# A change to a kernel

A Trainium2 kernel in Tile for eight cores. Each change is traced through the code before it is run; then its result is given, and at the end why.

## The inputs

From the reference program:

~~~python
kernel_name = 'mk_sandwich_d1_jaxref_r4_6f7050'
~~~

The reference program's inputs, by name, type and shape, before any split over the cores:

~~~text
L0_attn_x: bfloat16 [2, 2048, 256]
L0_attn_w_qkv: bfloat16 [256, 768]
L0_attn_w_proj: bfloat16 [256, 256]
L0_attn_q_gamma: bfloat16 [16]
L0_attn_q_beta: bfloat16 [16]
L0_attn_k_gamma: bfloat16 [16]
L0_attn_k_beta: bfloat16 [16]
L0_ffn_router_w: bfloat16 [8, 256]
L0_ffn_experts_bias: bfloat16 [8]
L0_ffn_w1: bfloat16 [8, 256, 512]
L0_ffn_w3: bfloat16 [8, 256, 512]
L0_ffn_w2: bfloat16 [8, 512, 256]
L0_ffn_sw1: bfloat16 [1, 256, 512]
L0_ffn_sw3: bfloat16 [1, 256, 512]
L0_ffn_sw2: bfloat16 [1, 512, 256]
~~~

## The kernel

This version passes the check below.

~~~python
import concourse.bass as bass
import concourse.tile as tile
from concourse import mybir
from concourse.masks import make_identity
from collections import defaultdict
from contextlib import ExitStack
F32 = mybir.dt.float32
BF = mybir.dt.bfloat16
HF = mybir.dt.float16
U32 = mybir.dt.uint32
I32 = mybir.dt.int32
ALU = mybir.AluOpType
ACTF = mybir.ActivationFunctionType
AX = mybir.AxisListType
ET = mybir.EngineType
EPS = 1e-5
P = 128
NB = 4
NT = 16
H = 16
D = 16
C = 256
E = 9
HID = 512
RSQRT_MAGIC = float(0x5F3759DF)
SAFE = 80.0
def input_shard_spec():
    return {"L0_attn_x": ("core_a", None, None)}
def kernel(tc, ins, outs):
    nc = tc.nc
    out = outs[0]
    x = ins["L0_attn_x"]
    V, S, G, PE, SY = nc.vector, nc.scalar, nc.gpsimd, nc.tensor, nc.sync
    with ExitStack() as ctx:
        const = ctx.enter_context(tc.sbuf_pool(name="const", bufs=1))
        work = ctx.enter_context(tc.sbuf_pool(name="work", bufs=2))
        small = ctx.enter_context(tc.sbuf_pool(name="small", bufs=4))
        ptp = ctx.enter_context(tc.sbuf_pool(name="ptp", bufs=4))
        pss = ctx.enter_context(tc.psum_pool(name="pss", bufs=2))
        psa = ctx.enter_context(tc.psum_pool(name="psa", bufs=1))
        psx = ctx.enter_context(tc.psum_pool(name="psx", bufs=3))
        pid = SY.partition_id()
        gq = const.tile([P, D], BF, name="gq")
        bq = const.tile([P, D], BF, name="bq")
        gk = const.tile([P, D], BF, name="gk")
        wqkv = const.tile([P, 2, 768], BF, name="wqkv")
        S.dma_start(out=wqkv[:], in_=ins["L0_attn_w_qkv"][:, :].rearrange("(c p) n -> p c n", p=P))
        S.dma_start(out=gq[:], in_=ins["L0_attn_q_gamma"][:].partition_broadcast(P))
        S.dma_start(out=bq[:], in_=ins["L0_attn_q_beta"][:].partition_broadcast(P))
        S.dma_start(out=gk[:], in_=ins["L0_attn_k_gamma"][:].partition_broadcast(P))
        xt = []
        for j in range(4):
            t = const.tile([P, 4, C], BF, name=f"x{j}")
            off = ((pid + j) % 4) * 512
            SY.dma_start(out=t[:], in_=x[0, bass.ds(off, 512), :].rearrange("(p n) d -> p n d", n=4))
            xt.append(t)
        ident = const.tile([P, P], BF, name="ident")
        make_identity(nc, ident[:])
        identh = const.tile([P, P], HF, name="identh")
        V.tensor_copy(identh[:], ident[:])
        KT = const.tile([P, 4, 2048], HF, name="KT")
        QT = const.tile([P, 4, 512], HF, name="QT")
        VA = const.tile([P, NT, H, D + 1], HF, name="VA")
        shift = const.tile([P, NB, H], HF, name="shift")
        kaug = [const.tile([P, H, 32], HF, name=f"kaug{i}") for i in range(4)]
        qaug = const.tile([P, H, 32], HF, name="qaug")
        nhalf = const.tile([P, 1], F32, name="nhalf")
        G.memset(nhalf[:], -0.5)
        for t in kaug + [qaug]:
            G.memset(t[:].bitcast(U32), 0)
        for t in kaug:
            G.memset(t[:, :, D], 1.0)
        G.memset(VA[:, :, :, D], 1.0)
        iota8 = const.tile([P, 8], F32, name="iota8")
        G.iota(iota8[:], [[1, 8]], base=0, channel_multiplier=0, allow_small_or_imprecise_dtypes=True)
        ebias = const.tile([P, 8], BF, name="ebias")
        rw = const.tile([8, C], BF, name="rw")
        rwT = const.tile([P, 2, 8], HF, name="rwT")
        wp = const.tile([P, 2, C], BF, name="wp")
        w1 = const.tile([P, E, 2, HID], BF, name="w1")
        w3 = const.tile([P, E, 2, HID], BF, name="w3")
        w2 = const.tile([P, E, 4, C], BF, name="w2")
        SY.dma_start(out=wp[:], in_=ins["L0_attn_w_proj"][:, :].rearrange("(c p) n -> p c n", p=P))
        SY.dma_start(out=ebias[:], in_=ins["L0_ffn_experts_bias"][:].partition_broadcast(P))
        SY.dma_start(out=rw[:], in_=ins["L0_ffn_router_w"][:, :])
        for e in [8] + list(range(8)):
            if e == 8:
                a, b, c = ins["L0_ffn_sw1"][0, :, :], ins["L0_ffn_sw3"][0, :, :], ins["L0_ffn_sw2"][0, :, :]
            else:
                a, b, c = ins["L0_ffn_w1"][e, :, :], ins["L0_ffn_w3"][e, :, :], ins["L0_ffn_w2"][e, :, :]
            SY.dma_start(out=w1[:, e], in_=a.rearrange("(c p) h -> p c h", p=P))
            SY.dma_start(out=w3[:, e], in_=b.rearrange("(c p) h -> p c h", p=P))
            SY.dma_start(out=w2[:, e], in_=c.rearrange("(k p) d -> p k d", p=P))
        wc = const.tile([P, 2, 768], HF, name="wc")
        def centre(lo):
            src = wqkv[:, :, lo:lo + 256].rearrange("p c (h d) -> p c h d", d=D)
            mw = small.tile([P, 2, H], F32, name="mw")
            V.tensor_reduce(mw[:], src, AX.X, ALU.add)
            for c in range(2):
                V.scalar_tensor_tensor(wc[:, c, lo:lo + 256].rearrange("p (h d) -> p h d", d=D),
                                       mw[:, c].unsqueeze(2).broadcast_to([P, H, D]), -1.0 / D, src[:, c],
                                       ALU.mult, ALU.add)
        qa = const.tile([P, D], F32, name="qa")
        qb = const.tile([P, D], F32, name="qb")
        flag = const.tile([P, 1], I32, name="flag")
        def q_affine():
            V.scalar_tensor_tensor(qa[:], gq[:], 0.25, gk[:], ALU.mult, ALU.mult)
            V.scalar_tensor_tensor(qb[:], bq[:], 0.25, gk[:], ALU.mult, ALU.mult)
            am = small.tile([P, 1], F32, name="am")
            V.tensor_reduce(am[:], qa[:], AX.X, ALU.max, apply_absolute_value=True)
            bm = small.tile([P, 1], F32, name="bm")
            V.tensor_reduce(bm[:], qb[:], AX.X, ALU.add, apply_absolute_value=True)
            mb = small.tile([P, 1], F32, name="mb")
            V.tensor_scalar(mb[:], am[:], 4.0, bm[:], ALU.mult, ALU.add)
            V.tensor_scalar(flag[:], mb[:], SAFE / 8.0, None, ALU.is_gt)
            V.tensor_scalar(shift[:].rearrange("p n h -> p (n h)"), mb[:].broadcast_to([P, NB * H]), -4.0, None, ALU.mult)
        def rsqrt(dst, v, shape):
            y = small.tile(shape, F32, name="ry")
            V.tensor_scalar(y[:].bitcast(I32), v.bitcast(I32), -0.5, RSQRT_MAGIC, ALU.mult, ALU.add)
            for it in range(2):
                a = small.tile(shape, F32, name="ra")
                V.scalar_tensor_tensor(a[:], y[:], -0.5, y[:], ALU.mult, ALU.mult)
                V.tensor_tensor(a[:], a[:], v, ALU.mult)
                y2 = small.tile(shape, F32, name="ry")
                V.scalar_tensor_tensor(dst if it == 1 else y2[:], a[:], 1.5, y[:], ALU.add, ALU.mult)
                y = y2
        xh = {}
        def norm(tbs):
            k = len(tbs)
            mv = small.tile([P, k, 2], F32, name=f"xmv{k}")
            for i, tb in enumerate(tbs):
                st = small.tile([P, 6], F32, name="st")
                V.bn_stats(st[:], xt[tb // 4][:, tb % 4, :])
                V.bn_aggr(mv[:, i, :], st[:])
            ve = small.tile([P, k], F32, name=f"xve{k}")
            V.tensor_scalar(ve[:], mv[:, :, 1], EPS, None, ALU.add)
            rs = small.tile([P, k], F32, name=f"xrs{k}")
            G.tensor_tensor(rs[:], ve[:], nhalf[:].broadcast_to([P, k]), ALU.pow)
            for i, tb in enumerate(tbs):
                if i % 2 == 0:
                    xh[tb // 2] = work.tile([P, 2, C], HF, name="xh", bufs=4)
                V.tensor_scalar(xh[tb // 2][:, i % 2, :], xt[tb // 4][:, tb % 4, :], mv[:, i, 0:1], rs[:, i:i + 1],
                                ALU.subtract, ALU.mult)
        xTs, kin, kss, kau = {}, {}, {}, {}
        def stA(pr):
            px = psx.tile([P, 2, 2, P], HF, name="x")
            for i in range(2):
                for c in range(2):
                    PE.transpose(px[:, c, i, :], xh[pr][:, i, c * P:(c + 1) * P], identh[:])
            xT = const.tile([P, 2, 2, P], HF, name=f"xTo{pr}") if pr < 2 else work.tile([P, 2, 2, P], HF, name="xT")
            V.tensor_copy(xT[:], px[:])
            xTs[pr] = xT
        def stB(pr, i):
            xT = xTs[pr]
            t = psx.tile([P, 512], F32, name="x")
            for c in range(2):
                PE.matmul(t[:], lhsT=xT[:, c, i, :], rhs=wc[:, c, 256:768], start=c == 0, stop=c == 1)
            if i == 0:
                kin[pr] = work.tile([P, 2, C], HF, name="kin")
                kss[pr] = small.tile([P, 2, H], F32, name="kss")
            S.copy(kin[pr][:, i, :], t[:, :C])
            S.copy(VA[:, 2 * pr + i, :, :D], t[:, C:].rearrange("p (h d) -> p h d", d=D))
            sq = work.tile([P, C], HF, name="sq")
            G.tensor_tensor(sq[:], kin[pr][:, i, :], kin[pr][:, i, :], ALU.mult)
            V.tensor_reduce(kss[pr][:, i, :], sq[:].rearrange("p (h d) -> p h d", d=D), AX.X, ALU.add)
            if i == 1:
                knorm(pr)
        def knorm(pr, eng=None):
            v = small.tile([P, 2, H], F32, name="kv")
            V.tensor_scalar(v[:], kss[pr][:], 1.0 / D, EPS, ALU.mult, ALU.add)
            rs = small.tile([P, 2, H], F32, name="krs")
            rsqrt(rs[:], v[:], [P, 2, H])
            kau[pr] = kaug[2 * (pr % 2):2 * (pr % 2) + 2]
            for i in range(2):
                (eng or G).tensor_tensor(kau[pr][i][:, :, :D], kin[pr][:, i, :].rearrange("p (h d) -> p h d", d=D),
                                         rs[:, i, :].unsqueeze(2).broadcast_to([P, H, D]), ALU.mult)
        def stC(pr):
            pt = psx.tile([P, 4, 2, P], HF, name="x")
            for i in range(2):
                for g in range(4):
                    PE.transpose(pt[:, g, i, :], kau[pr][i][:, 4 * g:4 * g + 4, :].rearrange("p h d -> p (h d)"), identh[:])
            V.tensor_copy(KT[:, :, pr * 256:(pr + 1) * 256].rearrange("p g (i t) -> p g i t", i=2), pt[:])
        def stQ(n):
            xT, i = xTs[n // 2], n % 2
            pq = psx.tile([P, 512], F32, name="x")
            for c in range(2):
                PE.matmul(pq[:, :C], lhsT=xT[:, c, i, :], rhs=wc[:, c, :256], start=c == 0, stop=c == 1)
            sq = work.tile([P, C], F32, name="sqq")
            S.activation(sq[:], pq[:, :C], ACTF.Square)
            q1 = work.tile([P, H, D], F32, name="q1")
            V.tensor_tensor(q1[:], pq[:, :C].rearrange("p (h d) -> p h d", d=D),
                            qa[:].unsqueeze(1).broadcast_to([P, H, D]), ALU.mult)
            ss = small.tile([P, H], F32, name="ssq")
            V.tensor_reduce(ss[:], sq[:].rearrange("p (h d) -> p h d", d=D), AX.X, ALU.add)
            vq = small.tile([P, H], F32, name="vq")
            V.tensor_scalar(vq[:], ss[:], 1.0 / D, EPS, ALU.mult, ALU.add)
            rq = small.tile([P, H], F32, name="rq")
            rsqrt(rq[:], vq[:], [P, H])
            V.tensor_tensor(q1[:], q1[:], rq[:].unsqueeze(2).broadcast_to([P, H, D]), ALU.mult)
            V.tensor_tensor(qaug[:, :, :D], q1[:], qb[:].unsqueeze(1).broadcast_to([P, H, D]), ALU.add)
            V.tensor_copy(qaug[:, :, D], shift[:, n, :])
        def stQT(n):
            pt = psx.tile([P, 4, P], HF, name="x")
            for g in range(4):
                PE.transpose(pt[:, g, :], qaug[:, 4 * g:4 * g + 4, :].rearrange("p h d -> p (h d)"), identh[:])
            V.tensor_copy(QT[:, :, n * P:(n + 1) * P], pt[:])
        avs, pts = {}, {}
        def qk(i):
            n, tb, p = i // 32, (i // 2) % 16, i % 2
            s = pss.tile([P, 1024], F32, name="s")
            for g in range(4):
                for b in range(2):
                    r = 2 * p + b
                    PE.matmul(s[:, b * 512 + g * P:b * 512 + (g + 1) * P],
                              lhsT=KT[32 * r:32 * r + 32, g, tb * P:(tb + 1) * P],
                              rhs=QT[32 * r:32 * r + 32, g, n * P:(n + 1) * P], start=True, stop=True)
            return s
        def av(i):
            pt = pts.pop(i)
            n, tb, p = i // 32, (i // 2) % 16, i % 2
            if i % 32 == 0:
                avs[n] = psa.tile([P, H, D + 1], F32, name="av")
            a = avs[n]
            for b in range(2):
                for g in range(4):
                    h = 4 * g + 2 * p + b
                    PE.matmul(a[:, h, :], lhsT=pt[:, b * 512 + g * P:b * 512 + (g + 1) * P],
                              rhs=VA[:, tb, h, :], start=(i % 32 == 0 and b == 0 and g == 0),
                              stop=(tb == NT - 1), skip_group_check=True)
        def ln_stats(src):
            st = small.tile([P, 6], F32, name="lst")
            V.bn_stats(st[:], src)
            mv = small.tile([P, 2], F32, name="lmv")
            V.bn_aggr(mv[:], st[:])
            ve = small.tile([P, 1], F32, name="ve")
            V.tensor_scalar(ve[:], mv[:, 1:2], EPS, None, ALU.add)
            rs = small.tile([P, 1], F32, name="lrs")
            G.tensor_tensor(rs[:], ve[:], nhalf[:], ALU.pow)
            return mv, rs
        blk = defaultdict(dict)
        def h_out(n):
            B, a = blk[n], avs[n]
            rec = small.tile([P, H], F32, name="rec")
            V.reciprocal(rec[:], a[:, :, D])
            B["o"] = work.tile([P, H, D], HF, name="o")
            V.tensor_tensor(B["o"][:], a[:, :, :D], rec[:].unsqueeze(2).broadcast_to([P, H, D]), ALU.mult)
        def h_oT(n):
            B = blk[n]
            po = psx.tile([P, 2, P], HF, name="x")
            for c in range(2):
                PE.transpose(po[:, c, :], B["o"][:, 8 * c:8 * c + 8, :].rearrange("p h d -> p (h d)"), identh[:])
            B["oT"] = work.tile([P, 2, P], HF, name="oT")
            V.tensor_copy(B["oT"][:], po[:])
        def h_proj(n):
            B = blk[n]
            pp = psx.tile([P, 512], F32, name="x")
            for c in range(2):
                PE.matmul(pp[:, :C], lhsT=B["oT"][:, c, :], rhs=wp[:, c, :], start=c == 0, stop=c == 1)
            mv, rs = ln_stats(pp[:, :C])
            t = work.tile([P, C], F32, name="t")
            V.tensor_scalar(t[:], pp[:, :C], mv[:, 0:1], rs[:], ALU.subtract, ALU.mult)
            x1 = work.tile([P, C], F32, name="x1", bufs=3)
            V.tensor_tensor(x1[:], t[:], xt[0][:, n, :], ALU.add)
            mv, rs = ln_stats(x1[:])
            xn = work.tile([P, C], HF, name="xn")
            V.tensor_scalar(xn[:], x1[:], mv[:, 0:1], rs[:], ALU.subtract, ALU.mult)
            B["x1"], B["xn"] = x1, xn
        def h_xT(n):
            B = blk[n]
            px = psx.tile([P, 2, P], HF, name="x")
            for c in range(2):
                PE.transpose(px[:, c, :], B["xn"][:, c * P:(c + 1) * P], identh[:])
            B["xT"] = work.tile([P, 2, P], HF, name="x2T")
            V.tensor_copy(B["xT"][:], px[:])
        def h_router(n):
            B = blk[n]
            pl = psx.tile([P, 512], F32, name="x")
            for i in range(2):
                PE.matmul(pl[:, :8], lhsT=B["xT"][:, i, :], rhs=rwT[:, i, :], start=i == 0, stop=i == 1)
            lg = small.tile([P, 8], F32, name="lg")
            V.tensor_tensor(lg[:], pl[:, :8], ebias[:], ALU.add)
            mx = small.tile([P, 8], F32, name="mx")
            V.max(mx[:], lg[:])
            ix = small.tile([P, 8], U32, name="ix")
            V.max_index(ix[:], mx[:], lg[:])
            dl = small.tile([P, 1], F32, name="dl")
            V.tensor_tensor(dl[:], mx[:, 0:1], mx[:, 1:2], ALU.subtract)
            ixf = small.tile([P, 2], F32, name="ixf")
            V.tensor_copy(ixf[:], ix[:, 0:2])
            B["dl"], B["ixf"] = dl, ixf
        def h_weights(n):
            B = blk[n]
            th0 = small.tile([P, 1], F32, name="th0")
            S.activation(th0[:], B["dl"][:], ACTF.Tanh, scale=0.5)
            wa = small.tile([P, 1], F32, name="wa")
            V.tensor_scalar(wa[:], th0[:], 1.0, 0.25, ALU.add, ALU.mult)
            wb = small.tile([P, 1], F32, name="wb")
            V.tensor_scalar(wb[:], wa[:], -1.0, 0.5, ALU.mult, ALU.add)
            cw1 = small.tile([P, 8], F32, name="cw1")
            V.tensor_scalar(cw1[:], iota8[:], B["ixf"][:, 0:1], wa[:], ALU.is_equal, ALU.mult)
            cw2 = small.tile([P, 8], F32, name="cw2")
            V.tensor_scalar(cw2[:], iota8[:], B["ixf"][:, 1:2], wb[:], ALU.is_equal, ALU.mult)
            B["cw"] = small.tile([P, 8], F32, name="cw")
            V.tensor_tensor(B["cw"][:], cw1[:], cw2[:], ALU.add)
        order = [8] + list(range(8))
        def m_half(n, ei, half, silu):
            B, e = blk[n], order[ei]
            gu = psx.tile([P, 2, 2, P], F32, name="x")
            for wi, w in enumerate((w1, w3)):
                for k in range(2):
                    hb = 2 * half + k
                    for c in range(2):
                        PE.matmul(gu[:, wi, k, :], lhsT=w[:, e, c, hb * P:(hb + 1) * P], rhs=B["xT"][:, c, :],
                                  start=c == 0, stop=c == 1)
            if half == 0:
                B["h", ei] = work.tile([P, 4, P], BF, name="h", bufs=3)
            h = B["h", ei][:, 2 * half:2 * half + 2, :]
            th = work.tile([P, 2, P], F32, name="th", bufs=3)
            if silu:
                S.activation(th[:], gu[:, 0], ACTF.Silu)
                V.scalar_tensor_tensor(h, th[:], 2.0, gu[:, 1], ALU.mult, ALU.mult)
            else:
                S.activation(th[:], gu[:, 0], ACTF.Tanh, scale=0.5)
                sg = work.tile([P, 2, P], F32, name="sg", bufs=3)
                V.scalar_tensor_tensor(sg[:], th[:], 1.0, gu[:, 0], ALU.add, ALU.mult)
                V.tensor_tensor(h, sg[:], gu[:, 1], ALU.mult)
        def m_down(n, ei):
            B, e = blk[n], order[ei]
            h = B.pop(("h", ei))
            py = psx.tile([P, 512], F32, name="x")
            for k in range(4):
                PE.matmul(py[:, :C], lhsT=h[:, k, :], rhs=w2[:, e, k, :], start=k == 0, stop=k == 3)
            if ei == 0:
                B["acc"] = work.tile([P, C], F32, name="acc")
                V.tensor_scalar(B["acc"][:], py[:, :C], 0.5, None, ALU.mult)
            else:
                V.scalar_tensor_tensor(B["acc"][:], py[:, :C], B["cw"][:, e:e + 1], B["acc"][:], ALU.mult, ALU.add)
        def m_final(n):
            B = blk[n]
            mv, rs = ln_stats(B["acc"][:])
            t = work.tile([P, C], F32, name="t")
            V.tensor_scalar(t[:], B["acc"][:], mv[:, 0:1], rs[:], ALU.subtract, ALU.mult)
            mine = work.tile([P, C], BF, name="mine")
            V.tensor_tensor(mine[:], t[:], B["x1"][:], ALU.add)
            every = work.tile([P, 8, C], BF, name="every", bufs=4)
            with tc.collective(replica_groups=[list(range(8))], shared_outs=[every[:]], sems=1) as cc:
                (recv,) = cc.sems
                cc.remote_dma_broadcast_einops(every[:], mine[:], remote_sem=recv, repeat="R p f -> S p R f")
                cc.wait_inc(recv, 16, acquire=[every[:]])
            SY.dma_start(out=out[:, :, :].flatten().rearrange("(r p n d) -> n p r d", r=8, p=P, n=4)[n], in_=every[:])
        def router_w():
            prw = psx.tile([P, 2, 8], BF, name="x")
            for c in range(2):
                PE.transpose(prw[:, c, :], rw[:, c * P:(c + 1) * P], ident[:8, :8])
            V.tensor_copy(rwT[:], prw[:])
        def true_max():
            G.memset(shift[:], 0.0)
            for j in range(4):
                norm([4 * j + i for i in range(4)])
                for pr in (2 * j, 2 * j + 1):
                    stA(pr)
                    stB(pr, 0)
                    stB(pr, 1)
                    stC(pr)
            for n in range(NB):
                stQ(n)
                stQT(n)
            mxs = const.tile([P, NB, H, 2], F32, name="mxs")
            for n in range(NB):
                for h in range(H):
                    g, r = h // 4, h % 4
                    for c in range(2):
                        s = pss.tile([P, 1024], F32, name="s")
                        for k in range(2):
                            lo = c * 1024 + k * 512
                            PE.matmul(s[:, k * 512:(k + 1) * 512], lhsT=QT[32 * r:32 * r + 32, g, n * P:(n + 1) * P],
                                      rhs=KT[32 * r:32 * r + 32, g, lo:lo + 512], start=True, stop=True)
                        V.tensor_reduce(mxs[:, n, h, c:c + 1], s[:], AX.X, ALU.max)
            mx1 = const.tile([P, NB, H], F32, name="mx1")
            V.tensor_reduce(mx1[:], mxs[:], AX.X, ALU.max)
            V.tensor_scalar(shift[:], mx1[:], -1.0, None, ALU.mult)
        total = NB * 32
        with tc.manual_schedule(engines={ET.PE, ET.Activation}):
            q_affine()
            centre(256)
            S.copy(wc[:, :, 512:], wqkv[:, :, 512:])
            centre(0)
            far = nc.values_load(flag[0:1, 0:1], engines=(ET.PE, ET.Activation, ET.DVE, ET.Pool), min_val=0, max_val=1)
            with tc.If(far > 0):
                true_max()
            norm([0, 1])
            stA(0)
            stB(0, 0)
            stB(0, 1)
            stQ(0)
            norm([2, 3])
            stA(1)
            stB(1, 0)
            stB(1, 1)
            norm([4, 5, 6, 7])
            stA(2)
            stQT(0)
            stC(0)
            side = defaultdict(list)
            def at(step, f, *a):
                side[step].append(lambda: f(*a))
            at(0, stB, 2, 0)
            at(1, stC, 1)
            at(1, stB, 2, 1)
            at(2, stA, 3)
            at(4, stC, 2)
            for m in range(3, 8):
                if m % 2 == 0:
                    at(max(0, 4 * m - 18), norm, [2 * m + i for i in range(4)])
                if m > 3:
                    at(4 * m - 12, stA, m)
                at(4 * m - 9, stB, m, 0)
                at(4 * m - 8, stB, m, 1)
                at(4 * m - 3, stC, m)
            at(24, router_w)
            for n, st in ((1, 22), (2, 48), (3, 80)):
                at(st, stQ, n)
                at(st + 6, stQT, n)
            end = 0
            for n in range(NB):
                b = 32 * (n + 1)
                at(b, h_out, n)
                at(b + 1, h_oT, n)
                at(b + 2, h_proj, n)
                at(b + 8, h_xT, n)
                at(b + 9, h_router, n)
                at(b + 11, h_weights, n)
                for k in range(18):
                    st = b + 10 + (k * 32 // 18 if n < NB - 1 else k)
                    at(st, m_half, n, k // 2, k % 2, st >= total)
                    if k % 2 == 1:
                        at(st + 2, m_down, n, k // 2)
                at(st + 3, m_final, n)
                end = max(end, st + 4)
            s_next = qk(0)
            ready = []
            for i in range(end):
                if i < total:
                    s_cur = s_next
                    if i + 1 < total:
                        s_next = qk(i + 1)
                    pts[i] = ptp.tile([P, 1024], BF, name="pt")
                    S.activation(pts[i][:], s_cur[:], ACTF.Exp)
                while ready and (ready[0] % 32 or i >= ready[0] + 2):
                    av(ready.pop(0))
                if i < total:
                    ready.append(i)
                    if i % 32 == 31 and i == total - 1:
                        while ready:
                            av(ready.pop(0))
                for f in side[i]:
                    f()
~~~

## The check

Each version is built for the chip and then run in the instruction-level simulator with its race detector on. The run must end, and the outputs must be finite and agree with the reference within bounds. A version can fail by a data race, a semaphore race, a deadlock, NaN or inf, wrong values, a read of memory that it has not written, or a refusal by the build. The simulator fills memory that was never written with NaN and refuses most reads of bytes that still belong to an earlier tile. Tile gives a tile its slot at its first write; tiles of one tag take their slots in the order in which the code first writes them, while other ready work may be reordered; a deadlock over slots is found when the kernel is built. The race detector takes semaphore waits and drains, with what follows from them, as order. Queue order serves between TensorE's matmuls and transposes, except in the row-tile case below; on another engine it does not order a compute instruction's write after an earlier compute instruction's read, whatever the distance. It also counts as data races, when nothing orders them, two engines on one PSUM bank and 32-partition quadrant, reads included; two matmuls from different row tiles of one tiling mode into one bank and quadrant; and two Pool instructions in which different Q7 cores both read or both write the same 16 partitions, the cores being counted from each operand's start partition. A wait on an engine's compute instruction covers its earlier compute instructions. Most reads of SBUF or PSUM bytes last written under another tensor's name are refused, padding included.

## Change 1, to the kernel above

~~~diff
--- before.py
+++ after.py
@@ -44,10 +44,10 @@
         bq = const.tile([P, D], BF, name="bq")
         gk = const.tile([P, D], BF, name="gk")
         wqkv = const.tile([P, 2, 768], BF, name="wqkv")
-        S.dma_start(out=wqkv[:], in_=ins["L0_attn_w_qkv"][:, :].rearrange("(c p) n -> p c n", p=P))
         S.dma_start(out=gq[:], in_=ins["L0_attn_q_gamma"][:].partition_broadcast(P))
         S.dma_start(out=bq[:], in_=ins["L0_attn_q_beta"][:].partition_broadcast(P))
         S.dma_start(out=gk[:], in_=ins["L0_attn_k_gamma"][:].partition_broadcast(P))
+        S.dma_start(out=wqkv[:], in_=ins["L0_attn_w_qkv"][:, :].rearrange("(c p) n -> p c n", p=P))
         xt = []
         for j in range(4):
             t = const.tile([P, 4, C], BF, name=f"x{j}")
@@ -57,7 +57,6 @@
         ident = const.tile([P, P], BF, name="ident")
         make_identity(nc, ident[:])
         identh = const.tile([P, P], HF, name="identh")
-        V.tensor_copy(identh[:], ident[:])
         KT = const.tile([P, 4, 2048], HF, name="KT")
         QT = const.tile([P, 4, 512], HF, name="QT")
         VA = const.tile([P, NT, H, D + 1], HF, name="VA")
@@ -91,11 +90,14 @@
             SY.dma_start(out=w1[:, e], in_=a.rearrange("(c p) h -> p c h", p=P))
             SY.dma_start(out=w3[:, e], in_=b.rearrange("(c p) h -> p c h", p=P))
             SY.dma_start(out=w2[:, e], in_=c.rearrange("(k p) d -> p k d", p=P))
-        wc = const.tile([P, 2, 768], HF, name="wc")
+        wcs = {k: const.tile([P, 2, 768], HF, name=k + "wc") for k in ("", "f")}
+        pf = [""]
         def centre(lo):
+            wc = wcs[pf[0]]
             src = wqkv[:, :, lo:lo + 256].rearrange("p c (h d) -> p c h d", d=D)
             mw = small.tile([P, 2, H], F32, name="mw")
             V.tensor_reduce(mw[:], src, AX.X, ALU.add)
+            yield
             for c in range(2):
                 V.scalar_tensor_tensor(wc[:, c, lo:lo + 256].rearrange("p (h d) -> p h d", d=D),
                                        mw[:, c].unsqueeze(2).broadcast_to([P, H, D]), -1.0 / D, src[:, c],
@@ -121,9 +123,8 @@
                 a = small.tile(shape, F32, name="ra")
                 V.scalar_tensor_tensor(a[:], y[:], -0.5, y[:], ALU.mult, ALU.mult)
                 V.tensor_tensor(a[:], a[:], v, ALU.mult)
-                y2 = small.tile(shape, F32, name="ry")
-                V.scalar_tensor_tensor(dst if it == 1 else y2[:], a[:], 1.5, y[:], ALU.add, ALU.mult)
-                y = y2
+                last, y = y, None if it else small.tile(shape, F32, name="ry")
+                V.scalar_tensor_tensor(dst if it else y[:], a[:], 1.5, last[:], ALU.add, ALU.mult)
         xh = {}
         def norm(tbs):
             k = len(tbs)
@@ -136,9 +137,10 @@
             V.tensor_scalar(ve[:], mv[:, :, 1], EPS, None, ALU.add)
             rs = small.tile([P, k], F32, name=f"xrs{k}")
             G.tensor_tensor(rs[:], ve[:], nhalf[:].broadcast_to([P, k]), ALU.pow)
+            yield
             for i, tb in enumerate(tbs):
                 if i % 2 == 0:
-                    xh[tb // 2] = work.tile([P, 2, C], HF, name="xh", bufs=4)
+                    xh[tb // 2] = work.tile([P, 2, C], HF, name=pf[0] + "xh", bufs=4)
                 V.tensor_scalar(xh[tb // 2][:, i % 2, :], xt[tb // 4][:, tb % 4, :], mv[:, i, 0:1], rs[:, i:i + 1],
                                 ALU.subtract, ALU.mult)
         xTs, kin, kss, kau = {}, {}, {}, {}
@@ -147,63 +149,90 @@
             for i in range(2):
                 for c in range(2):
                     PE.transpose(px[:, c, i, :], xh[pr][:, i, c * P:(c + 1) * P], identh[:])
-            xT = const.tile([P, 2, 2, P], HF, name=f"xTo{pr}") if pr < 2 else work.tile([P, 2, 2, P], HF, name="xT")
+            if pr < 2:
+                xT = const.tile([P, 2, 2, P], HF, name=f"{pf[0]}xTo{pr}")
+            else:
+                xT = work.tile([P, 2, 2, P], HF, name=pf[0] + "xT")
+            yield
             V.tensor_copy(xT[:], px[:])
             xTs[pr] = xT
-        def stB(pr, i):
-            xT = xTs[pr]
+        def kv(pr, i):
             t = psx.tile([P, 512], F32, name="x")
             for c in range(2):
-                PE.matmul(t[:], lhsT=xT[:, c, i, :], rhs=wc[:, c, 256:768], start=c == 0, stop=c == 1)
+                PE.matmul(t[:], lhsT=xTs[pr][:, c, i, :], rhs=wcs[pf[0]][:, c, 256:768], start=c == 0, stop=c == 1)
+            return t
+        def evac_kv(pr, i, t):
             if i == 0:
-                kin[pr] = work.tile([P, 2, C], HF, name="kin")
-                kss[pr] = small.tile([P, 2, H], F32, name="kss")
+                kin[pr] = work.tile([P, 2, C], HF, name=pf[0] + "kin")
             S.copy(kin[pr][:, i, :], t[:, :C])
             S.copy(VA[:, 2 * pr + i, :, :D], t[:, C:].rearrange("p (h d) -> p h d", d=D))
-            sq = work.tile([P, C], HF, name="sq")
+        def stB(pr, i):
+            t = kv(pr, i)
+            yield
+            evac_kv(pr, i, t)
+            if i == 0:
+                kss[pr] = small.tile([P, 2, H], F32, name="kss")
+            sq = work.tile([P, C], HF, name=pf[0] + "sq")
             G.tensor_tensor(sq[:], kin[pr][:, i, :], kin[pr][:, i, :], ALU.mult)
             V.tensor_reduce(kss[pr][:, i, :], sq[:].rearrange("p (h d) -> p h d", d=D), AX.X, ALU.add)
             if i == 1:
                 knorm(pr)
-        def knorm(pr, eng=None):
+        def kscale(eng, pr, i, rs):
+            kau[pr] = kaug[2 * (pr % 2):2 * (pr % 2) + 2]
+            eng.tensor_tensor(kau[pr][i][:, :, :D], kin[pr][:, i, :].rearrange("p (h d) -> p h d", d=D),
+                              rs.unsqueeze(2).broadcast_to([P, H, D]), ALU.mult)
+        def knorm(pr):
             v = small.tile([P, 2, H], F32, name="kv")
             V.tensor_scalar(v[:], kss[pr][:], 1.0 / D, EPS, ALU.mult, ALU.add)
             rs = small.tile([P, 2, H], F32, name="krs")
             rsqrt(rs[:], v[:], [P, 2, H])
-            kau[pr] = kaug[2 * (pr % 2):2 * (pr % 2) + 2]
             for i in range(2):
-                (eng or G).tensor_tensor(kau[pr][i][:, :, :D], kin[pr][:, i, :].rearrange("p (h d) -> p h d", d=D),
-                                         rs[:, i, :].unsqueeze(2).broadcast_to([P, H, D]), ALU.mult)
-        def stC(pr):
-            pt = psx.tile([P, 4, 2, P], HF, name="x")
-            for i in range(2):
+                kscale(G, pr, i, rs[:, i, :])
+        def stC(pr, blocks=(0, 1)):
+            pt = psx.tile([P, 4, len(blocks), P], HF, name="x")
+            for k, i in enumerate(blocks):
                 for g in range(4):
-                    PE.transpose(pt[:, g, i, :], kau[pr][i][:, 4 * g:4 * g + 4, :].rearrange("p h d -> p (h d)"), identh[:])
-            V.tensor_copy(KT[:, :, pr * 256:(pr + 1) * 256].rearrange("p g (i t) -> p g i t", i=2), pt[:])
-        def stQ(n):
-            xT, i = xTs[n // 2], n % 2
+                    PE.transpose(pt[:, g, k, :], kau[pr][i][:, 4 * g:4 * g + 4, :].rearrange("p h d -> p (h d)"), identh[:])
+            lo = (2 * pr + blocks[0]) * P
+            V.tensor_copy(KT[:, :, lo:lo + len(blocks) * P].rearrange("p g (i t) -> p g i t", t=P), pt[:])
+        def qmm(n):
             pq = psx.tile([P, 512], F32, name="x")
             for c in range(2):
-                PE.matmul(pq[:, :C], lhsT=xT[:, c, i, :], rhs=wc[:, c, :256], start=c == 0, stop=c == 1)
-            sq = work.tile([P, C], F32, name="sqq")
-            S.activation(sq[:], pq[:, :C], ACTF.Square)
-            q1 = work.tile([P, H, D], F32, name="q1")
+                PE.matmul(pq[:, :C], lhsT=xTs[n // 2][:, c, n % 2, :], rhs=wcs[pf[0]][:, c, :256], start=c == 0, stop=c == 1)
+            return pq
+        def qscale(n, pq, rq):
+            q1 = work.tile([P, H, D], F32, name=pf[0] + "q1")
             V.tensor_tensor(q1[:], pq[:, :C].rearrange("p (h d) -> p h d", d=D),
                             qa[:].unsqueeze(1).broadcast_to([P, H, D]), ALU.mult)
+            yield
+            V.tensor_tensor(q1[:], q1[:], rq.unsqueeze(2).broadcast_to([P, H, D]), ALU.mult)
+            V.tensor_tensor(qaug[:, :, :D], q1[:], qb[:].unsqueeze(1).broadcast_to([P, H, D]), ALU.add)
+            V.tensor_copy(qaug[:, :, D], shift[:, n, :])
+        def stQ(n):
+            pq = qmm(n)
+            yield
+            sq = work.tile([P, C], F32, name=pf[0] + "sqq")
+            S.activation(sq[:], pq[:, :C], ACTF.Square)
+            rq = small.tile([P, H], F32, name="rq")
+            sc = qscale(n, pq, rq[:])
+            next(sc)
             ss = small.tile([P, H], F32, name="ssq")
             V.tensor_reduce(ss[:], sq[:].rearrange("p (h d) -> p h d", d=D), AX.X, ALU.add)
             vq = small.tile([P, H], F32, name="vq")
             V.tensor_scalar(vq[:], ss[:], 1.0 / D, EPS, ALU.mult, ALU.add)
-            rq = small.tile([P, H], F32, name="rq")
             rsqrt(rq[:], vq[:], [P, H])
-            V.tensor_tensor(q1[:], q1[:], rq[:].unsqueeze(2).broadcast_to([P, H, D]), ALU.mult)
-            V.tensor_tensor(qaug[:, :, :D], q1[:], qb[:].unsqueeze(1).broadcast_to([P, H, D]), ALU.add)
-            V.tensor_copy(qaug[:, :, D], shift[:, n, :])
-        def stQT(n):
+            finish(sc)
+        def stQT(n, eng=None):
             pt = psx.tile([P, 4, P], HF, name="x")
             for g in range(4):
                 PE.transpose(pt[:, g, :], qaug[:, 4 * g:4 * g + 4, :].rearrange("p h d -> p (h d)"), identh[:])
-            V.tensor_copy(QT[:, :, n * P:(n + 1) * P], pt[:])
+            if eng is None:
+                V.tensor_copy(QT[:, :, n * P:(n + 1) * P], pt[:])
+            else:
+                eng.copy(QT[:, :, n * P:(n + 1) * P], pt[:])
+        def finish(gen):
+            for _ in gen or ():
+                pass
         avs, pts = {}, {}
         def qk(i):
             n, tb, p = i // 32, (i // 2) % 16, i % 2
@@ -312,6 +341,7 @@
                     for c in range(2):
                         PE.matmul(gu[:, wi, k, :], lhsT=w[:, e, c, hb * P:(hb + 1) * P], rhs=B["xT"][:, c, :],
                                   start=c == 0, stop=c == 1)
+            yield
             if half == 0:
                 B["h", ei] = work.tile([P, 4, P], BF, name="h", bufs=3)
             h = B["h", ei][:, 2 * half:2 * half + 2, :]
@@ -354,16 +384,20 @@
                 PE.transpose(prw[:, c, :], rw[:, c * P:(c + 1) * P], ident[:8, :8])
             V.tensor_copy(rwT[:], prw[:])
         def true_max():
+            pf[0] = "f"
             G.memset(shift[:], 0.0)
+            finish(centre(256))
+            finish(centre(0))
+            S.copy(wcs["f"][:, :, 512:], wqkv[:, :, 512:])
             for j in range(4):
-                norm([4 * j + i for i in range(4)])
+                finish(norm([4 * j + i for i in range(4)]))
                 for pr in (2 * j, 2 * j + 1):
-                    stA(pr)
-                    stB(pr, 0)
-                    stB(pr, 1)
+                    finish(stA(pr))
+                    finish(stB(pr, 0))
+                    finish(stB(pr, 1))
                     stC(pr)
             for n in range(NB):
-                stQ(n)
+                finish(stQ(n))
                 stQT(n)
             mxs = const.tile([P, NB, H, 2], F32, name="mxs")
             for n in range(NB):
@@ -379,46 +413,79 @@
             mx1 = const.tile([P, NB, H], F32, name="mx1")
             V.tensor_reduce(mx1[:], mxs[:], AX.X, ALU.max)
             V.tensor_scalar(shift[:], mx1[:], -1.0, None, ALU.mult)
+            pf[0] = ""
+            for d in (xh, xTs, kin, kss, kau):
+                d.clear()
         total = NB * 32
-        with tc.manual_schedule(engines={ET.PE, ET.Activation}):
+        with tc.manual_schedule(engines={ET.PE, ET.Activation, ET.DVE}):
+            V.tensor_copy(identh[:], ident[:])
             q_affine()
-            centre(256)
-            S.copy(wc[:, :, 512:], wqkv[:, :, 512:])
-            centre(0)
             far = nc.values_load(flag[0:1, 0:1], engines=(ET.PE, ET.Activation, ET.DVE, ET.Pool), min_val=0, max_val=1)
             with tc.If(far > 0):
                 true_max()
-            norm([0, 1])
-            stA(0)
-            stB(0, 0)
-            stB(0, 1)
-            stQ(0)
-            norm([2, 3])
-            stA(1)
-            stB(1, 0)
-            stB(1, 1)
-            norm([4, 5, 6, 7])
-            stA(2)
-            stQT(0)
-            stC(0)
+            S.copy(wcs[""][:, :, 512:], wqkv[:, :, 512:])
+            n0, n1, ck, cq = norm([0, 1]), norm([2, 3]), centre(256), centre(0)
+            next(ck)
+            next(n0)
+            finish(ck)
+            finish(n0)
+            a0, a1, a2 = stA(0), stA(1), stA(2)
+            next(a0)
+            next(cq)
+            finish(a0)
+            finish(cq)
+            k0, k1, pq = kv(0, 0), kv(0, 1), qmm(0)
+            next(n1)
+            sq0 = work.tile([P, 3, C], F32, name="sq0", bufs=1)
+            ss0 = small.tile([P, 3, H], F32, name="ss0")
+            v0 = small.tile([P, 3, H], F32, name="v0")
+            rs0 = small.tile([P, 3, H], F32, name="rs0")
+            for i, t in enumerate((k0, k1, pq)):
+                S.activation(sq0[:, i, :], t[:, :C], ACTF.Square)
+            evac_kv(0, 0, k0)
+            evac_kv(0, 1, k1)
+            finish(n1)
+            for i in range(2):
+                V.tensor_reduce(ss0[:, i, :], sq0[:, i, :].rearrange("p (h d) -> p h d", d=D), AX.X, ALU.add)
+            sc = qscale(0, pq, rs0[:, 2, :])
+            next(sc)
+            V.tensor_reduce(ss0[:, 2, :], sq0[:, 2, :].rearrange("p (h d) -> p h d", d=D), AX.X, ALU.add)
+            V.tensor_scalar(v0[:], ss0[:], 1.0 / D, EPS, ALU.mult, ALU.add)
+            next(a1)
+            rsqrt(rs0[:], v0[:], [P, 3, H])
+            kscale(G, 0, 1, rs0[:, 1, :])
+            kscale(V, 0, 0, rs0[:, 0, :])
+            finish(sc)
+            finish(a1)
+            b10, b11 = stB(1, 0), stB(1, 1)
+            next(b10)
+            next(b11)
+            stC(0, (0,))
+            stQT(0, S)
+            stC(0, (1,))
+        with tc.manual_schedule(engines={ET.PE, ET.Activation}):
             side = defaultdict(list)
             def at(step, f, *a):
                 side[step].append(lambda: f(*a))
-            at(0, stB, 2, 0)
-            at(1, stC, 1)
-            at(1, stB, 2, 1)
-            at(2, stA, 3)
-            at(4, stC, 2)
+            posts = [b10, b11]
+            n4 = norm([4, 5, 6, 7])
+            finish(n4)
+            at(0, stA, 2)
+            at(2, stB, 2, 0)
+            at(2, stC, 1)
+            at(3, stB, 2, 1)
+            at(1, stA, 3)
+            at(6, stC, 2)
             for m in range(3, 8):
                 if m % 2 == 0:
                     at(max(0, 4 * m - 18), norm, [2 * m + i for i in range(4)])
                 if m > 3:
-                    at(4 * m - 12, stA, m)
-                at(4 * m - 9, stB, m, 0)
-                at(4 * m - 8, stB, m, 1)
-                at(4 * m - 3, stC, m)
+                    at(4 * m - 11, stA, m)
+                at(4 * m - 9 + (m == 3), stB, m, 0)
+                at(4 * m - 8 + (m == 3), stB, m, 1)
+                at(4 * m - 2, stC, m)
             at(24, router_w)
-            for n, st in ((1, 22), (2, 48), (3, 80)):
+            for n, st in ((1, 21), (2, 48), (3, 80)):
                 at(st, stQ, n)
                 at(st + 6, stQT, n)
             end = 0
@@ -434,9 +501,9 @@
                     st = b + 10 + (k * 32 // 18 if n < NB - 1 else k)
                     at(st, m_half, n, k // 2, k % 2, st >= total)
                     if k % 2 == 1:
-                        at(st + 2, m_down, n, k // 2)
-                at(st + 3, m_final, n)
-                end = max(end, st + 4)
+                        at(st + 3, m_down, n, k // 2)
+                at(st + 4, m_final, n)
+                end = max(end, st + 5)
             s_next = qk(0)
             ready = []
             for i in range(end):
@@ -446,12 +513,18 @@
                         s_next = qk(i + 1)
                     pts[i] = ptp.tile([P, 1024], BF, name="pt")
                     S.activation(pts[i][:], s_cur[:], ACTF.Exp)
+                for g in posts:
+                    finish(g)
+                posts = []
                 while ready and (ready[0] % 32 or i >= ready[0] + 2):
                     av(ready.pop(0))
                 if i < total:
                     ready.append(i)
-                    if i % 32 == 31 and i == total - 1:
+                    if i == total - 1:
                         while ready:
                             av(ready.pop(0))
                 for f in side[i]:
-                    f()
+                    g = f()
+                    if g is not None:
+                        next(g)
+                        posts.append(g)
~~~

### Trace

1. The hunks, in order.
- The `wqkv` load is issued after the three gamma/beta loads.
- The `identh` copy moves into the scheduled region.
- `wc` becomes `wcs[""]` and `wcs["f"]`; `centre` becomes a generator.
- `rsqrt` takes two `ry` tiles instead of three.
- `norm`, `stA`, `stB`, `stQ` and `m_half` become generators; some tags take the prefix `f` inside `true_max`.
- `kv`, `evac_kv`, `kscale`, `qmm` and `qscale` are split out; `stC` takes `blocks`; `stQT` takes an engine.
- `true_max` drains its generators and clears the dicts.
- The prologue is rewritten with DVE under manual order, using `sq0`, `ss0`, `v0` and `rs0`.
- The step table shifts; `m_down`, `m_final` and `end` move by one.
- The main loop runs `posts` after each Exp.

2. Loads and `identh`: every read of `identh` is a transpose emitted after `V.tensor_copy(identh[:], ident[:])`, inside and outside the `If`. `qa`, `qb` and `flag` come from `q_affine`, ahead of `values_load`. Tile tracks the DMA writes, so their new order loses nothing.

3. `rsqrt`: does `None` get indexed? At `it=0`, `last` is the seed and `y` a fresh tile, which is written. At `it=1`, `last` is that tile and `y` is None, but the output is `dst`. Two Newton steps remain. `rs0` at [P,3,H] is 192 bytes, and `ry` takes the largest shape.

4. Who writes `wcs` before the reads? In the main path `S.copy(wcs[""][:, :, 512:]...)`, `finish(ck)` for columns 256:512 and `finish(cq)` for 0:256 all precede `kv(0, 0)` and `qmm(0)`. In the branch, `pf[0]="f"` is set first and all three parts of `wcs["f"]` are written before `stB`. After the branch `pf[0]=""` and the dicts are cleared, so no branch tile is read under the main path.

5. SBUF growth: `fwc` 3072, `fxTo` 2048, `fxh` 4096, `fxT` 2048, `fkin` 2048, `fsq` 1024, `fsqq` 2048, `fq1` 2048, `sq0` 3072, `ss0`, `v0` and `rs0` 768 each, the larger `ry` and `ra` 512 together, about 24.3 KB. The old sum is near 109.5 KB const, 51.2 KB work, 8.2 KB ptp and some 7.3 KB small. The total is about 200 KB against roughly 213 KB usable (208 KiB by the Trainium skill's page "SBUF — State Buffer"). It fits with more than 5 KiB over. PSUM stays 4+1+3 banks.

6. Prologue slots in `psx`, three banks, with PE, ACT and DVE in fixed order.
- `a0` is tile 1, `k0`, `k1` tiles 2 and 3, `pq` tile 4. Tile 4 needs tile 1 released: `finish(a0)` is a DVE copy placed earlier.
- `next(a1)` is tile 5. It needs one of `k0`, `k1` and `pq` done: ACT runs three Squares, then `evac_kv(0, 0, k0)`, none of which needs tile 5.
- `next(b10)`, `next(b11)` are tiles 6 and 7. They take two of the slots of `k0`, `k1` and `pq`, whose last readers are ACT evacuations, the `sq0` Square and the first half of `qscale`.

7. Can `stC(0, (0,))`, `stQT(0, S)` and `stC(0, (1,))` deadlock? Tiles 6 and 7 stay held until `finish(g)` after Exp(0), and Exp(0) needs `qk(0)`, which needs QT. Tile 8 takes tile 5's slot, released by `finish(a1)`, and is freed by the DVE copy to KT. Tile 9 then takes that free slot and is freed by ACT's copy to QT; tile 10 follows and is freed by DVE. Slots come from a free pool, so two long-held tiles do not block the third slot. Only a strict rotation would block, and allocation from a free pool is not that. Then `qk(0)`, `qk(1)`, Exp(0) and the posts follow.

8. Can `posts` jam the loop? At step i, PE has already been given `qk(i+1)`. A held generator is evacuated by ACT after Exp(i+1), which depends on that earlier `qk(i+1)` and on a `ptp` slot. At i=35 the live tiles are 34 and the new one after `av(32)`, `av(33)` ran at 34, so four slots suffice. A PE stall on `psx` in the sides of i therefore never stands before what releases it. DVE is outside the manual order here.

9. KT timing: `qk(4m)` is emitted at iteration 4m-1, before sides. `stC(m)` is at 4m-2: m=1 at 2, m=2 at 6, m=7 at 26. Each is just in time. `kau[1]` is set by `b11` at step 0; `kau[2]` by `stB(2,1)`, begun at 3, finished at 4; `kau[3]` begun at 5, finished at 6; `kau[7]` begun at 20, finished at 21.

10. `xTs`: `stA(2)` begins at 0, finishes at 1, `stB(2,0)` reads at 2. `stA(3)` 1 to 2, read at 4. `stA(7)` 17 to 18, read at 19. `xT` has two slots: pr 4 is written at step 6, after pr 2's last read at 3. `norm([8..11])` finishes at step 1 and reuses `xh` slots read by `stA(0)` and `stA(1)`.

11. V and Q: `VA` for pr 1 is written at step 0 and first read by `av(4)` at iteration 5; pr 7 is written at 20 and 21, read from 29. `stQ(1)` 21 to 22, `stQT(1)` 27, `qk(32)` at 31. Q blocks 2 and 3 have more room.

12. MLP: does the `h` tag (three slots) run out? Last block, b=128: the half-0 posts fall at b+11, 13, 15, and the downs at b+14, 16, 18; two are live, three at most. Each down follows its half-1 post by two steps. `end` is 155+5=160, and `m_final` at 159 still runs; no post remains open. `acc` needs two slots: n's final at b+44 precedes the next first write at b+46.

13. Values and legality: `sq0` squares the fp32 PSUM values, slightly finer than squaring fp16. `rs0[:, 0]`, `[:, 1]` and `[:, 2]` scale K block 0, K block 1 and Q. `kscale(V, ...)` and `kscale(G, ...)` touch only SBUF, in different `kaug` tiles. `stQT(0, S)` reads PSUM on ACT, which the Trainium skill's page "PSUM — Partial Sum Buffer" permits. `pq` is read by ACT and DVE in one bank, a pair that collides by that page; Tile's bank tracking orders two engines on one tensor's bank, so it closes.

14. Weighed: the riskiest new access is the transpose of `stQT(0, S)` into the only free `psx` bank while `b10` and `b11` hold two; the preceding DVE copy in `stC(0, (0,))` closes it. The KT deadlines are tight but met. The forecast is that the version passes.

Verdict before the run: it passes the check (chance of passing: 82 in 100).

### Result

The version passed the check.

## Why change 1 passed

A near version read memory that it had not written, or went out of bounds:

~~~text
concourse.bass_interp.WorkerFailure: Worker process crashed during simulation: 1 (exit code 1), 2 (exit code 1), 3 (exit code 1), 4 (exit code 1), 5 (exit code 1), 6 (exit code 1), 7 (exit code 1), 8 (exit code 1)
Worker 1 raised RuntimeError: Attempt to read data for sbuf tensor fxT_445 (id: 95) accessed memory that's uninitialized
(The other workers' errors are in this exception's `raised`, and on stderr.)
~~~

From that version to this one:

~~~diff
--- before.py
+++ after.py
@@ -415,4 +415,6 @@
             V.tensor_scalar(shift[:], mx1[:], -1.0, None, ALU.mult)
             pf[0] = ""
+            for d in (xh, xTs, kin, kss, kau):
+                d.clear()
         total = NB * 32
         with tc.manual_schedule(engines={ET.PE, ET.Activation, ET.DVE}):
@@ -473,6 +475,6 @@
             at(2, stC, 1)
             at(3, stB, 2, 1)
-            at(4, stA, 3)
-            at(7, stC, 2)
+            at(1, stA, 3)
+            at(6, stC, 2)
             for m in range(3, 8):
                 if m % 2 == 0:
@@ -480,6 +482,6 @@
                 if m > 3:
                     at(4 * m - 11, stA, m)
-                at(4 * m - 9, stB, m, 0)
-                at(4 * m - 8, stB, m, 1)
+                at(4 * m - 9 + (m == 3), stB, m, 0)
+                at(4 * m - 8 + (m == 3), stB, m, 1)
                 at(4 * m - 2, stC, m)
             at(24, router_w)
~~~

The easiest place to break was the lookup `xTs[pr]` in `kv`. `true_max` and the main path share that Python dict, and both are emitted even though the arm runs only if `far > 0`. `stA` now stores its tile only after its `yield`, one step after it is begun.

In the near version `at(4, stA, 3)` stored pr 3's tile at step 5, while `4 * m - 9` and `4 * m - 8` began `stB` for m = 3 at steps 3 and 4. With nothing cleared, `xTs[3]` still held the arm's `fxT` tile. The message reports an uninitialized read of `fxT_445`, so the arm did not write it; by the step table, `stB` for m = 3 makes the only lookups that come before their store, and `kv(3, 0)` is the first of them.

Here `at(1, stA, 3)` stores at step 2, and `+ (m == 3)` moves the reads to 4 and 5. The `d.clear()` loop leaves no arm tile to find; a missing entry would be a Python lookup error.

`at(7, stC, 2)` was a second, later fault there (not run): `qk(8)` is emitted at iteration 7 before that step's sides. `at(6, stC, 2)` meets it.

The deciding rule, that memory must be written before it is read, comes from the message.

On a chip. No chip run of this version is shown, and a pass in the simulator leaves that open.

The trace in hindsight. The forecast was right. Steps 4 and 10 decided it: cleared dicts, and `stA(3)` "1 to 2, read at 4". Step 9's recount of `stC` deadlines also holds: 2, 6, 26 against 3, 7, 27. Step 8 is false in "A held generator is evacuated by ACT after Exp(i+1)": `stA` is evacuated by `V.tensor_copy` and `norm` holds no PSUM tile; only `stB`, `stQ` and `m_half` begin on ACT. Step 7 rested on slots coming from a free pool; the pass settles that the build finds no deadlock there. Step 12's "`acc` needs two slots" is false by its own numbers: the final at b+44 comes before the next first write at b+46, so one slot would do. The pass also settles that the SBUF tiles fit, though not the sum of about 200 KB itself, and the bank sharing of `pq`, within the simulator.

To carry over. When stages become generators that publish into a dict also filled by a conditional arm, list for each key the step that stores it and the step that first reads it, and check that no entry from the arm survives to hide a late store.
